# A change to a kernel

A Trainium2 kernel in raw Bass. Each change is traced through the code before it is run; then its result is given, and at the end why.

## The inputs

The reference program's inputs, by name, type and shape:

~~~text
x: float32 [4096, 128]
adj: float32 [4096, 4096]
L0_gnn_kernel: float32 [128, 128]
L0_gnn_bias: float32 [128]
L0_gnn_beta: float32 [4096]
L1_gnn_H_v: float32 [128, 1]
L2_gnn_W: float32 [128, 256]
L2_gnn_b: float32 [128]
L3_gnn_Wq: float32 [128, 128]
L3_gnn_bq: float32 [128]
L3_gnn_Wk: float32 [128, 128]
L3_gnn_bk: float32 [128]
L3_gnn_Wv: float32 [128, 128]
L3_gnn_bv: float32 [128]
L3_gnn_Ws: float32 [128, 128]
L3_gnn_bs: float32 [128]
L3_gnn_Wb: float32 [384, 1]
~~~

## The kernel

This version passes the check below. Parts that the changes do not touch are left out, as marked.

~~~python
from contextlib import ExitStack
import numpy as np
import concourse.bass as bass
from concourse import mybir
F32 = mybir.dt.float32
BF16 = mybir.dt.bfloat16
F16 = mybir.dt.float16
I32 = mybir.dt.int32
ALU = mybir.AluOpType
ACT = mybir.ActivationFunctionType
AX = mybir.AxisListType
P = 128
N = 4096
T = N // P
NB = 8
# ... lines 16 to 19 left out
SEEN = 2 * (NQ - 1)
H = 4
C = P // H
NC = N // P
QC = 4
QW = QC * P
# ... lines 26 to 32 stand in the diff
FLAT = QUADS + 2 * NBUF
ZERO_ROW = NB * P * T * TB
DB = 3
DT = DB * TB
FIXED = (T - DT) // NBUF2 - 1
EARLY = 2 * MQ
EACH = (DB * T - EARLY) // (FIXED * NBUF2)
MOST2 = (T - DT) * NP // NBUF2
# ... lines 41 to 48 left out
def build(nc, x, adj_rows, k0, b0, beta, hv, w2, b2, wq, bq, wkvs, bkvs, wb, out, h1_table, h2_table, kv_table,
          adj_table, mask_table):
    ctx = ExitStack()
    with ctx:
        def sb(name, shape, dt=F32):
            return ctx.enter_context(nc.sbuf_tensor(name, shape, dt))
        def sem(name):
            return ctx.enter_context(nc.semaphore(name))
# ... lines 57 to 63 left out
        ident = sb("ident", [P, P])
# ... lines 65 to 85 left out
        work = sb("work", [P, 30592])
# ... lines 87 to 99 left out
        run = sb("run", [P, TB, T])
        stage = sb("stage", [P, NBUF, QC], I32)
        adj_stage = sb("adj_stage", [P, 2, QC], I32)
        node_flat = sb("node_flat", [P, FLAT * QC], I32)
# ... lines 104 to 114 left out
        step_at = sb("step_at", [P, STEPS])
        step_at2 = sb("step_at2", [P, MOST2])
        steps = sb("steps", [P, 2])
        stepsi = sb("stepsi", [P, 2], I32)
# ... lines 119 to 128 left out
        adj_flat = sb("adj_flat", [P, FLAT * QC], I32)
        pairs = sb("pairs", [P, 2 * NB + 1], I32)
        ring = work[:, 0:4 * 4096].rearrange("p (q m n) -> p q m n", q=NQ, m=MQ)
        selfterm = work[:, 16384:20480].rearrange("p (t f) -> p t f", t=T)
        degp = work[:, 20480:22528].rearrange("p (q n) -> p q n", q=NQ)
        half_sum = work[:, 16384:18432].rearrange("p (m n) -> p m n", m=MQ // 2)
        quarter_sum = work[:, 18432:19456].rearrange("p (m n) -> p m n", m=MQ // 4)
        hbeta = work[:, 19456:19968].rearrange("p (t f) -> p t f", t=TB)
        upd = work[:, 22528:23040].rearrange("p (t f) -> p t f", t=TB)
        inv = work[:, 23040:23044]
        ag = work[:, 29568:30592].rearrange("p (h c n) -> p h c n", h=4, c=HALF)
# ... lines 140 to 160 stand in the diff
        acc = work[:, 25344:29568].rearrange("p (t f) -> p t f", t=T + 1)
        acc3 = work[:, 25344:29700].rearrange("p (t h c) -> p t h c", t=T + 1, h=H)
        fin = work[:, 8704:12800].rearrange("p (v t f) -> p v t f", v=4, t=FT)
        qT = work[:, 20480:24704]
        xr = h_sb
        rden3 = work[:, 29700:29700 + H * T].rearrange("p (t h) -> p t h", h=H)
        zed3 = work[:, 29956:29956 + T]
        xz = h_wide[:, :, P:P + 1]
        prodw = work[:, 6656:7680].rearrange("p (t f) -> p t f", t=FT)
        ps = ctx.enter_context(nc.psum_tensor("ps", [P, 8, 512], F32))
# ... lines 171 to 192 left out
        staged2 = sem("staged2")
        ag_full = [sem(f"ag_full{h}") for h in range(4)]
        ag_stored = [sem(f"ag_stored{h}") for h in range(4)]
        qv_ready = sem("qv_ready")
        qv_done = sem("qv_done")
# ... lines 198 to 205 stand in the diff
        mean_done = sem("mean_done")
        lgT_ready = sem("lgT_ready")
        lg_done = sem("lg_done")
        mx_ready = {k: sem(f"mx_ready{k}") for k in (1, 3)}
        e_ready = {k: sem(f"e_ready{k}") for k in (1, 3)}
# ... lines 211 to 213 left out
        eT_outd = sem("eT_outd")
# ... lines 215 to 217 left out
        cap_ready = sem("cap_ready")
        mk_ready = sem("mk_ready")
        mk_free = sem("mk_free")
        mk_stored = [sem(f"mk_stored{b}") for b in range(NBUF)]
# ... lines 222 to 226 left out
        oT_out = sem("oT_out")
        o_done = sem("o_done")
# ... lines 229 to 251 left out
        slot_summed = [sem(f"slot_summed{q}") for q in range(NQ)]
        agg_done = sem("agg_done")
        agg_out = sem("agg_out")
        up_done = sem("up_done")
        up_used = sem("up_used")
# ... lines 257 to 263 stand in the diff
            primed += [mx_ready[k], e_ready[k], e_ready[k], al_ready[k], eT_done[k], eT_out[k]]
        link_ln = sem("link_ln")
        link_up = sem("link_up")
        link_m = sem("link_m")
        link_u = sem("link_u")
# ... lines 269 to 271 left out
        def wait(eng, s, value):
            if isinstance(value, int) and value <= 0:
                return
            eng.wait_ge(s, value)
        def settle(eng):
            eng.nop(nofuse=True)
        def each_tile(eng, body, n=T):
            for b in range(TB):
                body(b, b)
            with eng.Fori(1, n // TB) as i:
                for b in range(TB):
                    body(TB * i + b, b)
        def overlapped(eng, head, tail, lead=1, n=T):
# ... lines 285 to 289 left out
            with eng.Fori(1, n // TB - 1) as i:
# ... lines 291 to 297 left out
        def rows_stored(eng, k, t, b):
            wait(eng, row_stored[b], 4 * T * (k - 1) + 4 * (t - b))
        def wide_row(v):
            return v.rearrange("p (a f) -> p a f", a=1).to_broadcast([P, FT, P])
        class Quad:
            def __init__(self, turn, b, bufs=NBUF):
                self.turn, self.b, self.q, self.bufs = turn + b // bufs, b % bufs, bufs * turn + b, bufs
# ... lines 305 to 312 stand in the diff
            return last
        def sparse_quads(eng, body, beside=None, between=None):
            for turn in range(FIXED):
                for b in range(NBUF2):
                    body(Quad(turn, b, NBUF2))
                    if beside:
                        beside(turn * NBUF2 + b)
            if between:
                between()
            last = eng.value_load(stepsi[0:1, 1:2], min_val=FIXED + 1, max_val=MOST2)
            with eng.Fori(FIXED, last) as i:
                for b in range(NBUF2):
                    body(Quad(i, b, NBUF2))
            return last
        def first_sparse(eng):
            return eng.value_load(bounds[0:1, DT:DT + 1], min_val=DT, max_val=DT * NP)
# ... lines 329 to 340 stand in the diff
            def __init__(self, dve, s, per, turn=0):
                self.dve, self.s, self.per, self.base, self.n = dve, s, per, per * turn, 0
            def __call__(self, ins):
                self.n += 1
                assert self.n <= self.per
# ... lines 346 to 348 left out
            def end(self):
# ... lines 350 to 354 left out
        def _(sp):
# ... lines 356 to 395 left out
            def adj_read(eng, k, q):
                if k == 3:
                    eng.wait_ge(s_read, H * q + 1)
                else:
                    s, n = {1: (lgT_ready, 1), 2: (pv_done[2], 2)}[k]
                    eng.wait_ge(s, q + n)
            def load_adj(k):
                begin = first_sparse(sp) if k == 2 else 0
                bufs = BUFS[k]
                def load_index(g):
                    sp.dma_start(stage[:, g.b, :], node_flat[:, bass.ds(QC * g.q, QC)]).then_inc(ac_full[k][g.b], 16)
                def load(g):
                    q, b = g.q + begin, g.b
                    if k == 3:
                        t = quad_value(sp, quad_tile, q, T)
                        sp.dma_start(mk[:, b, :], mask_table[bass.ds(q * P, P), :]).then_inc(ac_full[k][b], 16)
                        sp.dma_start(qs[:, b, :], qT[:, bass.ds(t * P, P)]).then_inc(ac_full[k][b], 16)
                        return
                    sp.dma_start(ac[:, b, :, :], adj_table[bass.ds(q * P + P, P), :]
                                 .rearrange("p (c n) -> p c n", c=QC)).then_inc(ac_full[k][b], 16)
                def store_mask(g):
                    sp.wait_ge(mk_ready, g.q + 3)
                    settle(sp)
                    sp.dma_start(mask_table[bass.ds(g.q * P, P), :], mk[:, g.b, :]).then_inc(mk_stored[g.b], 16)
                def mask_stored(g):
                    sp.wait_ge(mk_stored[g.b], 16 * (g.turn + 1))
                    settle(sp)
                    sp.sem_inc(mk_free, 1)
                def step(g):
                    adj_read(sp, k, g.q)
                    if k != 2:
                        load_index(g.ahead(bufs - 1))
                    load(g.ahead(bufs - 1))
                    if k == 1:
                        store_mask(g)
                        mask_stored(g)
                for b in range(bufs - 1):
                    load(Quad(0, b, bufs))
                steps = sparse_quads(sp, step) if k == 2 else each_quad(sp, step)
                if k == 1:
                    end = Quad(steps, 0)
                    sp.wait_ge(mk_ready, end.q + 3)
                    for n in range(NBUF - 1):
                        sp.dma_start(mask_table[bass.ds((end.q + n) * P, P), :], mk[:, 0, :]).then_inc(mk_all, 16)
# ... lines 440 to 446 stand in the diff
            last = sp.value_load(pairs[0:1, 2 * NB:2 * NB + 1], min_val=1, max_val=QUADS // 2)
            for n in range(BEHIND):
                sp.dma_start(adj_table[bass.ds(last * (2 * P) + (n + 3) * P, P), :].rearrange("p (c n) -> p c n", c=QC),
                             zeros[:, :].rearrange("p (a n) -> p a n", a=1).to_broadcast([P, QC, P])).then_inc(pads, 16)
            store_rows(1)
            sp.wait_ge(tables_ready, 1)
            sp.wait_ge(pads, 16 * (5 + BEHIND))
            sp.wait_ge(ag_all, 1)
            load_adj(1)
            sp.wait_ge(link_e[1], 1)
            for b in range(NBUF - 1):
                sp.wait_ge(hg_full[1][b], 16 * QC * (Quad(0, b).turn + 1))
            for q in range(NQ):
                sp.dma_start(ring2[:, q, :, :], block_rows(0, q)).then_inc(slot_full[q], 16)
            store_rows(2)
            load_adj(2)
            store_rows(3)
            sp.wait_ge(post_done[3], T + 1)
            sp.wait_ge(q_out, T)
            load_adj(3)
# ... lines 467 to 472 left out
        def _(pool):
# ... lines 474 to 481 left out
            nc.gpsimd.iota(step_at[:, :], [[NBUF, STEPS]], 0, 0, True).then_inc(iotas, 1)
            nc.gpsimd.iota(step_at2[:, :], [[NBUF2, MOST2]], 0, 0, True).then_inc(iotas, 1)
# ... lines 484 to 490 left out
            nc.gpsimd.memset(ident[:, :], 0.0).then_inc(cst, 1)
# ... lines 492 to 495 left out
            nc.gpsimd.affine_select(out=ident[:, :], in_=ident[:, :], compare_op=ALU.not_equal, fill=1.0,
# ... lines 497 to 511 left out
            def place_quad(i, n):
                nc.gpsimd.tensor_copy(adj_stage[:, n, :], adj_flat[:, bass.ds(2 * QC * i + QC * n, QC)]).then_inc(adj_staged, 1)
# ... lines 514 to 535 left out
            with pool.Fori(0, 2 * NB) as n:
                pool.wait_ge(list_read, 2 * n + 4)
                settle(pool)
                first = pool.value_load(pairs[0:1, bass.ds(n, 1)], min_val=0, max_val=QUADS // 2)
                end = pool.value_load(pairs[0:1, bass.ds(n + 1, 1)], min_val=1, max_val=QUADS // 2)
                with pool.Fori(first, end) as i:
                    gather_pair(i)
            last = pool.value_load(pairs[0:1, 2 * NB:2 * NB + 1], min_val=1, max_val=QUADS // 2)
            gather_pair(last)
            half_gathered(last + 1, 3)
            store_half(last, 3)
            for h in range(3):
                pool.wait_ge(ag_stored[h], 16 * last + 32)
                settle(pool)
            pool.wait_ge(ag_stored[3], 16 * last + 32)
            settle(pool)
            pool.sem_inc(ag_all, 1)
            def gather_nodes(k):
                rows, table = {1: (hg1, h1_table), 2: (hg2, h2_table), 3: (kvg, kv_table)}[k]
                begin = first_sparse(pool) if k == 2 else 0
                bufs = BUFS[k]
                firsts = {1: NBUF - 1, 2: NBUF2, 3: NBUF - 1}
                def place_index(g):
                    nc.gpsimd.tensor_copy(stage[:, g.b, :], node_flat[:, bass.ds(QC * (g.q + begin), QC)]).then_inc(first_staged, 1)
                def gather(g):
                    b = g.b
                    if isinstance(g.q, int) and g.q < firsts[k]:
                        pool.wait_ge(first_staged, sum(firsts[n] for n in range(1, k)) + b + 1)
# ... lines 564 to 570 stand in the diff
                            out=rows[:, b, c, :], out_offset=None, in_=table,
                            in_offset=bass.IndirectOffsetOnAxis(ap=stage[:, b, c:c + 1], axis=0)).then_inc(hg_full[k][b], 16)
                def step(g):
                    pool.wait_ge(pv_done[k], g.q + 2)
                    gather(g.ahead(bufs - 1))
# ... lines 576 to 588 stand in the diff
                    settle(pool)
            pool.wait_ge(pads, 16 * (5 + BEHIND))
            gather_nodes(1)
            gather_nodes(2)
            pool.wait_ge(link_e[2], T // FT)
# ... lines 594 to 596 left out
        def _(act):
# ... lines 598 to 658 left out
            grown, nbest, alpha, part = (sm[:, 3 + NBUF * n:3 + NBUF * n + NBUF] for n in range(1, 5))
            def exps1(g):
# ... lines 661 to 664 left out
                nc.scalar.activation(alpha[:, b:b + 1], grown[:, b:b + 1], ACT.Exp).then_inc(al_ready[1], 1)
                nc.scalar.activation(e1[:, b % 2, :], ps[:, b % 2, :], ACT.Exp, bias=nbest[:, b:b + 1],
                                     accum_out=part[:, b:b + 1]).then_inc(e_ready[1], 1)
            def mask1(g):
                act.wait_ge(mk_free, g.q + 1)
                nc.scalar.activation(mk[:, g.b, :], ps[:, g.b % 2, :], ACT.Relu, bias=half_neg[:, 0:1],
                                     scale=-1.0).then_inc(mk_ready, 1)
            def turned1(g):
                act.wait_ge(eT_done[1], g.q + 2)
                act.wait_ge(pv_done[1], g.q + 2)
                nc.scalar.activation(eT[:, :, 0, :], ps[:, 3, :].rearrange("p (c n) -> p c n", c=QC),
# ... lines 676 to 682 left out
            exps1(Quad(0, 0))
            mask1(Quad(0, 0))
            each_quad(act, step1)
# ... lines 686 to 700 left out
            grown3, nbest3, alpha3, part3 = (sm[:, NBUF * H * (n + 1):NBUF * H * (n + 2)].rearrange("p (b h) -> p b h", b=NBUF)
# ... lines 702 to 713 left out
            def turned3(g, c):
                act.wait_ge(eT_done[3], QC * g.q + c + 2)
                act.wait_ge(pv_done[3], g.q + 2)
                nc.scalar.activation(eT[:, c, :, :], ps[:, 5, :].rearrange("p (h n) -> p h n", h=H),
                                     ACT.Copy).then_inc(eT_out[3], 1)
            def outputs3(g):
                act.wait_ge(pv_done[3], g.q + 3)
                act.wait_ge(o_done, g.q + 1)
                nc.scalar.activation(outT[:, :], ps[:, 7, 0:P], ACT.Copy).then_inc(oT_out, 1)
            def step3(g):
# ... lines 724 to 731 left out
            keys(Quad(0, 0))
            keys(Quad(0, 1))
            exps3(Quad(0, 0), range(H))
            rescale(Quad(0, 0))
            turned3(Quad(0, 0), 0)
            keys(Quad(0, 2))
            exps3(Quad(0, 1), (0,))
            each_quad(act, step3)
# ... lines 740 to 754 left out
        def _(dve):
# ... lines 756 to 760 left out
            def moments(k, count):
                if count is not None:
# ... lines 763 to 768 left out
                link(nc.vector.tensor_tensor(d, d, d, ALU.mult))
                link(nc.vector.tensor_scalar(a, a, 1.0 / P, EPS, ALU.mult, ALU.add))
                link(nc.vector.scalar_tensor_tensor(v, d, 0.25, a, ALU.mult, ALU.add))
# ... lines 772 to 775 left out
                link(nc.vector.scalar_tensor_tensor(nmean[:, :], a, -0.5, rstd[:, :], ALU.mult, ALU.mult))
                link(nc.vector.tensor_copy(lnw[:, 1, :], rstd[:, :]))
                link.end()
                nc.vector.tensor_copy(lnw[:, 0, :], nmean[:, :]).then_inc(ln_ready, 1)
            def node_terms(k):
                def score(t, b):
                    dve.wait_ge(ht_ready[1], t + 1)
                    wait(dve, post_done[1], t)
                    nc.vector.tensor_tensor_reduce(out=junk, in0=h_t[:, b, 0:P], in1=hv_bc[:, :], scale=1.0,
                                                   scalar=0.0, op0=ALU.mult, op1=ALU.add,
                                                   accum_out=h_t[:, b, P:P + 1]).then_inc(post_done[1], 1)
                def products(t, b):
# ... lines 788 to 791 left out
                    if k == 2:
                        nc.vector.tensor_copy(h_sb[:, t, :], ps[:, bank, P:2 * P])
                        ins = nc.vector.tensor_tensor(acc[:, t, :], ps[:, bank, 0:P], b2_bc[:, :], ALU.add)
# ... lines 795 to 806 left out
            def place(nb):
# ... lines 808 to 811 left out
                link(nc.vector.tensor_tensor_scan(flat(run), flat(gate), of_tile, 0.0, ALU.mult, ALU.add))
# ... lines 813 to 815 left out
                link(nc.vector.scalar_tensor_tensor(flat(pos), flat(flag), -2.0 * N, flat(pos), ALU.mult, ALU.add))
# ... lines 817 to 828 left out
                link(nc.vector.tensor_tensor_scan(ends4[:, :], ones[:, 0:TB], quads[:, :], last_end[:, 0:1],
                                                  ALU.mult, ALU.add))
                nc.vector.tensor_copy(ends[:, bass.ds(nb * TB + 1, TB)], ends4[:, :])
                link(nc.vector.tensor_copy(bounds[:, bass.ds(nb * TB + 1, TB)], ends4[:, :]))
                link(nc.vector.tensor_scalar(pairs[:, bass.ds(2 * nb + 1, 2)], bounds[:, bass.ds(nb * TB + 2, TB // 2, step=2)], 1,
                                             None, ALU.logical_shift_right))
                link.end()
            def code(nb, j):
# ... lines 837 to 844 left out
                nc.vector.tensor_tensor(coded[:, b, 0, :, :], coded[:, b, 1, :, :], iota_r[:, :]
                                        .rearrange("p (a m) -> p a m", a=1).to_broadcast([P, NC, T]), ALU.mult).then_inc(coded_ready, 1)
# ... lines 847 to 849 left out
            def lists(nb, j):
                n = nb * TB + j
                link = Link(dve, link_l, 1, n)
                begin = dve.value_load(bounds[0:1, bass.ds(n, 1)], min_val=0, max_val=QUADS - NP)
                place = bass.ds(QC * begin, NC)
# ... lines 855 to 858 left out
                nc.vector.scalar_tensor_tensor(idxf[:, 0, :], got, -0.5 * N, there, ALU.add, ALU.mult)
                link(nc.vector.scalar_tensor_tensor(idxf[:, 1, :], got, row0[:, bass.ds(n, 1)], there, ALU.add, ALU.mult))
                nc.vector.tensor_scalar(node_flat[:, place], idxf[:, 0, :], float(N), None, ALU.add)
                nc.vector.tensor_scalar(adj_flat[:, place], idxf[:, 1, :], float(TB), float(ZERO_ROW), ALU.mult,
                                        ALU.add).then_inc(list_read, 1)
                link.end()
            def number_quads():
# ... lines 866 to 871 left out
                link(nc.vector.tensor_tensor(qcmp[:, :, :], ends_in, qcmp[:, :, :], ALU.mult))
# ... lines 873 to 876 left out
                for n, (v, table) in enumerate(((tile, quad_tile), (first, quad_first))):
                    if n:
                        dve.wait_ge(qv_done, n)
                    for c in range(3):
                        ins = nc.vector.tensor_scalar(qdiag[:, c, :], ident[:, :], v[:, c:c + 1], None, ALU.mult)
# ... lines 882 to 884 left out
                link(nc.vector.tensor_scalar(cap[:, :], quad_first[:, :], LOW - HIGH, HIGH, ALU.mult, ALU.add))
# ... lines 886 to 888 left out
                nc.vector.tensor_reduce(steps[:, 0:1], step_at[:, :], AX.X, ALU.add)
                link(nc.vector.tensor_reduce(steps[:, 1:2], below[:, :], AX.X, ALU.add))
                link.end()
                nc.vector.tensor_copy(stepsi[:, :], steps[:, :]).then_inc(tables_ready, 1)
                dve.wait_ge(tables_ready, 1)
            def reduce_slot(nb, q):
# ... lines 895 to 904 left out
                link.end()
                nc.vector.tensor_tensor(degp[:, q, :], quarter_sum[:, 0, :], quarter_sum[:, 1, :],
                                        ALU.add).then_inc(slot_summed[q], 1)
            def update(nb):
# ... lines 909 to 915 left out
                for j in range(TB):
                    ins = nc.vector.scalar_tensor_tensor(upd[:, j, :], got[:, j, :], inv[:, j:j + 1],
                                                         x_sb[:, nb * TB + j, :], ALU.mult, ALU.add)
# ... lines 919 to 922 left out
                link.end()
                row_stats(1, nb)
            def block0(nb, last):
                for q in range(NQ):
                    reduce_slot(nb, q)
                    if last is not None:
                        if q == 0:
                            place(last)
                        else:
                            list_quarters(last, q - 1)
                        code(last, q)
                        if q > 1:
                            lists(last, q - 2)
# ... lines 936 to 939 left out
                if last is not None:
                    list_quarters(last, TB - 1)
                    lists(last, TB - 2)
                    lists(last, TB - 1)
# ... lines 944 to 953 left out
            link(nc.vector.tensor_tensor(halves, ident[:, 0:2 * NC], ident[:, 2 * NC:4 * NC], ALU.add))
            nc.vector.tensor_tensor(sel[:, :], halves[:, 0:NC], halves[:, NC:2 * NC], ALU.add)
            link(nc.vector.tensor_scalar(row0[:, :], row0[:, :], 0.5 * N * TB, 1.0 / TB, ALU.add, ALU.mult))
            link.end()
# ... lines 958 to 980 left out
            want = sm[:, 0:1]
            best, grown, nbest, alpha, part = (sm[:, 3 + NBUF * n:3 + NBUF * n + NBUF] for n in range(5))
            def logits(g):
                q, b = g.q, g.b
                adj_loaded(dve, 1, g)
                nodes_gathered(dve, 1, g)
                dve.wait_ge(lgT_ready, q + 1)
                wait(dve, lg_done, q)
                link = Link(dve, link_a, 1, q)
                link(nc.vector.tensor_scalar(neg, ac[:, b, :, :].rearrange("p c n -> p (c n)"), 0.0, NEG,
# ... lines 991 to 997 stand in the diff
                q, b = g.q, g.b
                old = best[:, (b - 1) % NBUF:(b - 1) % NBUF + 1]
                capped = cap[:, bass.ds(q, 1)]
                dve.wait_ge(lg_done, q + 2)
                link = Link(dve, link_m, 2, q)
                link(nc.vector.tensor_reduce(want, ps[:, b % 2, :], AX.X, ALU.max))
                link(nc.vector.scalar_tensor_tensor(best[:, b:b + 1], old, capped, want, ALU.min, ALU.max))
                link.end()
                nc.vector.scalar_tensor_tensor(grown[:, b:b + 1], old, capped, best[:, b:b + 1], ALU.min, ALU.subtract)
                nc.vector.tensor_scalar(nbest[:, b:b + 1], best[:, b:b + 1], -1.0, None, ALU.mult).then_inc(mx_ready[1], 1)
            def add_up(g):
                q, b = g.q, g.b
                t = quad_value(dve, quad_tile, q, T)
                total = totals[:, bass.ds(t, 1), :].rearrange("p t a -> p (t a)")
                dve.wait_ge(al_ready[1], q + 2)
                dve.wait_ge(e_ready[1], q + 3)
                settle(dve)
# ... lines 1015 to 1021 stand in the diff
            def finish1():
                link = Link(dve, link_e[1], 1 + GROUPS)
                def update(i):
                    for t in range(FT * i, FT * i + FT):
                        ins = nc.vector.scalar_tensor_tensor(x_sb[:, t, :], acc[:, t, :], rden[:, t, :], x_sb[:, t, :],
                                                             ALU.mult, ALU.add)
# ... lines 1028 to 1034 left out
                link.end()
# ... lines 1036 to 1040 left out
            nc.vector.tensor_scalar(hmean, ps[:, 6, 0:P], 1.0 / N, None, ALU.mult).then_inc(post_done[1], 1)
            dve.wait_ge(post_done[1], T + 1)
            nc.vector.memset(sm[:, 3:3 + NBUF], 0.0)
            nc.vector.memset(totals[:, :, :], 1.0)
            nc.vector.tensor_copy(acc, hmean.rearrange("p (a f) -> p a f", a=1)
                                  .to_broadcast([P, T + 1, P])).then_inc(state_reset[1], 1)
            dve.wait_ge(state_reset[1], 2)
            logits(Quad(0, 0))
            maxima(Quad(0, 0))
            logits(Quad(0, 1))
            end = Quad(each_quad(dve, step1), 0)
            dve.wait_ge(e_ready[1], end.q + 3)
# ... lines 1053 to 1057 left out
            def step2(g):
                q, b = g.q, g.b
                t = quad_value(dve, quad_tile, q + begin2, T)
                ahead = g.ahead(NBUF2)
                nodes_gathered(dve, 2, g)
                settle(dve)
                nc.vector.tensor_copy(stage[:, b, :], node_flat[:, bass.ds(QC * (ahead.q + begin2), QC)]).then_inc(staged2, 1)
                dve.wait_ge(pv_done[2], q + 3)
                settle(dve)
                nc.vector.tensor_tensor(acc[:, t, :], acc[:, t, :], ps[:, b, 0:P], ALU.add).then_inc(pv_read[2], 1)
# ... lines 1068 to 1072 left out
            link.end()
            for n, rows in enumerate((wkvs_sb, bkvs_bc)):
                ins = nc.vector.tensor_tensor_reduce(out=junks[:, n, :], in0=rows[:, 2 * P:3 * P], in1=wb_bc[:, P:2 * P], scale=1.0,
                                                     scalar=0.0, op0=ALU.mult, op1=ALU.add,
                                                     accum_out=rows[:, 3 * P:3 * P + 1])
            ins.then_inc(wb_ready, 1)
            nc.vector.memset(acc[:, T:T + 1, :], 0.0).then_inc(state_reset[2], 1)
            dve.wait_ge(state_reset[2], 2)
            begin2 = first_sparse(dve)
            def add_block(nb):
                rows = acc[:, TB * nb:TB * nb + TB, :]
# ... lines 1084 to 1091 left out
            sparse_quads(dve, step2, dense_added, lambda: add_block(DB - 1))
            dve.wait_ge(dense_read, DB)
            with dve.Fori(0, T // FT) as i:
# ... lines 1095 to 1097 left out
                link(nc.vector.scalar_tensor_tensor(xs, acc[:, tiles, :], 0.0, xs, ALU.max, ALU.add))
                link.end()
# ... lines 1100 to 1104 left out
            node_terms(3)
            best3, grown3, nbest3, alpha3, part3, capped3 = (
                sm[:, NBUF * H * (n + 1):NBUF * H * (n + 2)].rearrange("p (b h) -> p b h", b=NBUF) for n in range(6))
            per_head = (lambda v, n: v.rearrange("p (h a) -> p h a", a=1).to_broadcast([P, H, n]))
            def scores(g):
# ... lines 1110 to 1116 stand in the diff
                    settle(dve)
                    nc.vector.tensor_tensor_reduce(out=e[:, b % 2, h, :], in0=ps[:, 1 + h, :], in1=mk[:, b, :], scale=1.0,
                                                   scalar=capped3[:, b, h:h + 1], op0=ALU.subtract, op1=ALU.max,
                                                   accum_out=best3[:, b, h:h + 1]).then_inc(s_read, 1)
            def maxima3(g):
# ... lines 1122 to 1125 left out
                nc.vector.tensor_scalar(nbest3[:, b, :], best3[:, b, :], -SCALE, None, ALU.mult).then_inc(mx_ready[3], 1)
                nc.vector.tensor_scalar(capped3[:, (b + 1) % NBUF, :], best3[:, b, :], cap[:, bass.ds(q + 1, 1)], None,
                                        ALU.min).then_inc(cap_ready, 1)
            def turned3(g, c):
                dve.wait_ge(eT_done[3], QC * g.q + c + 2)
                dve.wait_ge(pv_done[3], g.q + 2)
                nc.vector.tensor_copy(eT[:, c, :, :], ps[:, 6, :].rearrange("p (h n) -> p h n", h=H)).then_inc(eT_outd, 1)
            def add_up3(g):
# ... lines 1134 to 1141 left out
                link(nc.vector.tensor_tensor(heads, heads, per_head(alpha3[:, b, :], C + 1), ALU.mult))
                link.end()
                nc.vector.tensor_tensor(total, total, part3[:, b, :], ALU.add)
                dve.wait_ge(o_done, q + 2)
# ... lines 1146 to 1150 left out
            def finish3():
# ... lines 1152 to 1156 left out
                def outputs(i):
                    tiles = slice(FT * i, FT * i + FT)
                    sums = zeds(i).rearrange("p (t a) -> p t a", a=1)
                    link(nc.vector.tensor_tensor(out_of(i).rearrange("p t (c h) -> p t h c", h=H),
                                                 acc3[:, tiles, :, 0:C],
                                                 rden3[:, tiles, :].rearrange("p t (h a) -> p t h a", a=1)
                                                 .to_broadcast([P, FT, H, C]), ALU.mult))
                    link(nc.vector.tensor_tensor(prodw, out_of(i), wide_row(wb_bc[:, 0:P]), ALU.mult))
# ... lines 1165 to 1177 left out
                def blend_tiles(i):
                    dve.wait_ge(gate_ready, i + 1)
                    for j in range(FT):
                        t = FT * i + j
                        ins = nc.vector.scalar_tensor_tensor(x_sb[:, t, :], fin[:, i, j, :], zed3[:, t:t + 1], x_sb[:, t, :],
                                                             ALU.mult, ALU.add)
# ... lines 1184 to 1192 left out
                link.end()
            def step3(g):
# ... lines 1195 to 1199 left out
            nc.vector.memset(sm[:, NBUF * H:2 * NBUF * H], 0.0)
            dve.wait_ge(state_reset[3], 2)
            nc.vector.memset(acc3[:, :, :, C:C + 1], 1.0).then_inc(state_reset[3], 1)
            dve.wait_ge(state_reset[3], 3)
            nc.vector.tensor_scalar(capped3[:, 0, :], best3[:, NBUF - 1, :], cap[:, 0:1], None, ALU.min).then_inc(cap_ready, 1)
            nc.vector.memset(qT[:, T * P:(T + 1) * P], 0.0).then_inc(post_done[3], 1)
            dve.wait_ge(post_done[3], T)
# ... lines 1207 to 1217 stand in the diff
        @block.tensor
        def _(pe):
            mm = nc.tensor.matmul
            pe.wait_ge(cst, 5)
            pe.wait_ge(iotas, 13)
            pe.wait_ge(ld, 16 * NLD)
            def project(k):
                def add_rows(t, b):
                    pe.wait_ge(ht_ready[1], t + 1)
                    mm(ps[:, 6, 0:P], ones[:, :], h_t[:, b, 0:P], start=isinstance(t, int) and t == 0,
                       stop=False).then_inc(mean_done, 1)
                def turn(t, b):
                    pe.wait_ge(ht_ready[k], t + 1)
                    wait(pe, hT_ready, T * (k - 2) + t - 1)
                    nc.tensor.transpose(ps[:, b % 2, 0:P], h_t[:, b, 0:P], ident[:, :]).then_inc(tr_done, 1)
                def multiply(t, b):
# ... lines 1234 to 1236 left out
                    if k == 2:
                        ins = mm(ps[:, bank, 0:2 * P], rows, w2_sb[:, :, :].rearrange("p a o -> p (a o)"), start=True, stop=True)
                    else:
                        wait(pe, q_out, t - 1)
                        pe.wait_ge(wb_ready, 1)
                        mm(ps[:, bank, 0:3 * P + 1], rows, wkvs_sb[:, :], start=True, stop=True)
                        ins = mm(ps[:, bank + 2, 0:P], wq_sb[:, :], rows, start=True, stop=True)
# ... lines 1244 to 1246 left out
                else:
                    overlapped(pe, turn, multiply)
            def places(nb):
# ... lines 1250 to 1252 left out
                mm(ps[:, 5, 128:256], tri[:, :], flags, start=True, stop=True)
                mm(ps[:, 5, 256:384], ones_b[:, :], flags, start=True, stop=True).then_inc(place_done, 1)
            def a_list(nb, j):
# ... lines 1256 to 1258 left out
                for m in range(T):
                    g = m % 4
                    ins = mm(ps[NC * g:NC * g + NC, 7 if j % 2 else 3, 0:P], coded[:, j % 2, 0, :, m], onehot[:, j % 2, :, m],
                             start=(m < 4), stop=(m >= T - 4))
                ins.then_inc(list_done, 1)
            def fold(nb, j):
                pe.wait_ge(list_out, nb * TB + j + 1)
                mm(ps[:, 7 if j % 2 else 3, P:P + NC], quarters[:, j % 2, :], sel[:, :], start=True, stop=True).then_inc(fold_done, 1)
            def block0(nb, last):
                pe.wait_ge(agg_out, 1 + nb)
                if last is not None:
                    places(last)
                for q in range(NQ):
                    pe.wait_ge(slot_full[q], 16 * (nb + 1))
                    for m in range(MQ):
                        ins = mm(ps[:, 0, :], h_sb[:, q * MQ + m, :], ring[:, q, m, :],
# ... lines 1275 to 1277 left out
                    else:
                        pe.wait_ge(hbeta_ready, nb + 1)
                        for j in range(TB):
                            ins = mm(ps[:, 0, j * P:(j + 1) * P], hbeta[:, j, :], ident[:, :], start=False, stop=(j == TB - 1))
                        ins.then_inc(agg_done, 1)
                    if last is not None:
                        if q:
                            fold(last, q - 1)
                        if q < NQ - 1:
                            a_list(last, q)
                for q in range(NQ):
                    pe.wait_ge(slot_summed[q], nb + 1)
                for j in range(TB):
                    for q in range(NQ):
                        ins = mm(ps[:, 6, j:j + 1], degp[:, q, j * P:(j + 1) * P], ones[:, 0:1],
                                 start=(q == 0), stop=(q == NQ - 1))
                ins.then_inc(deg_done, 1)
                if last is not None:
                    a_list(last, NQ - 1)
                pe.wait_ge(up_used, 1 + nb)
                pe.wait_ge(agg_out, nb + 2)
                for j in range(TB):
                    ins = mm(ps[:, 1, j * P:(j + 1) * P], aggT[:, j * P:(j + 1) * P], k0_sb[:, :], start=True, stop=True)
                ins.then_inc(up_done, 1)
                if last is not None:
                    fold(last, NQ - 1)
# ... lines 1304 to 1314 left out
            mm(ps[:, 6, 0:P], zeros[:, :], ident[:, :], start=False, stop=True).then_inc(mean_done, 1)
            for n in range(2):
# ... lines 1317 to 1319 left out
                mm(ps[:, 1, 0:3 * P], ones[:, :], qdiag[:, :, :].rearrange("p c n -> p (c n)"), start=True,
                   stop=True).then_inc(qv_done, 1)
            pe.wait_ge(tables_ready, 1)
            def logits(g):
                q, b = g.q, g.b
# ... lines 1325 to 1331 stand in the diff
                pe.wait_ge(e_ready[1], q + 3)
                pe.wait_ge(eT_out[1], q + 1)
                for c in range(QC):
                    ins = nc.tensor.transpose(ps[:, 3, c * P:(c + 1) * P], e1[:, b % 2, c * P:(c + 1) * P], ident[:, :])
                ins.then_inc(eT_done[1], 1)
                logits(g.ahead(1))
                pe.wait_ge(eT_out[1], q + 2)
# ... lines 1339 to 1345 stand in the diff
            project(2)
            pe.wait_ge(post_done[2], T)
            def neighbours(g):
                q, b = g.q, g.b
                adj_loaded(pe, 2, g)
                nodes_gathered(pe, 2, g)
                pe.wait_ge(pv_read[2], q + 1)
                for c in range(QC):
                    ins = mm(ps[:, b, 0:P], ac[:, b, c, :], hg2[:, b, c, :], start=(c == 0), stop=(c == QC - 1))
                ins.then_inc(pv_done[2], 1)
            def dense(u):
# ... lines 1357 to 1360 left out
                ins = mm(ps[:, 4 + nb, :], h_sb[:, m, :], ring2[:, q, m % MQ, :], start=(m == 0), stop=(m == T - 1))
# ... lines 1362 to 1365 left out
            def turn_block(nb):
                pe.wait_ge(agg_out, NB + nb + 2)
                pe.wait_ge(dense_read, nb)
                for j in range(TB):
                    ins = nc.tensor.transpose(ps[:, 7, j * P:(j + 1) * P], aggT2[:, j * P:(j + 1) * P], ident[:, :])
# ... lines 1371 to 1376 left out
                    dense(EARLY + EACH * j + n)
            for u in range(EARLY):
                dense(u)
            sparse_quads(pe, neighbours, dense_part, lambda: turn_block(DB - 1))
            project(3)
# ... lines 1382 to 1395 stand in the diff
                    rows = slice(C * h, C * h + C)
                    mm(ps[:, 1 + h, :], qs[rows, b, :], kT[rows, :], start=True, stop=True).then_inc(s_done, 1)
            def turn_exps(g, chunks):
                q, b = g.q, g.b
                pe.wait_ge(e_ready[3], H * q + H + 2)
                for c in chunks:
                    pe.wait_ge(eT_outd if c % 2 else eT_out[3], 2 * q + c // 2 + 1)
                    for h in range(H):
                        ins = nc.tensor.transpose(ps[:, 5 + c % 2, h * P:(h + 1) * P], e[:, b % 2, h, c * P:(c + 1) * P],
                                                  ident[:, :])
                    ins.then_inc(eT_done[3], 1)
            def values(g):
                q, b = g.q, g.b
                pe.wait_ge(pv_read[3], q + 2)
                for c in range(QC):
                    pe.wait_ge(eT_outd if c % 2 else eT_out[3], 2 * q + c // 2 + 2)
                    for h in range(H):
                        ins = mm(ps[C * h:C * h + C, 7, 0:P], kvg[:, b, c, P + C * h:P + C * h + C], eT[:, c, h, :],
                                 start=(c == 0), stop=(c == QC - 1))
                ins.then_inc(pv_done[3], 1)
            def turn_outputs(g):
                pe.wait_ge(oT_out, g.q + 2)
                pe.wait_ge(pv_read[3], g.q + 2)
                nc.tensor.transpose(ps[:, 7, P:2 * P], outT[:, :], ident[:, :]).then_inc(o_done, 1)
            def step3(g):
                turn_exps(g, (2, 3))
                scores(g.ahead(2))
                values(g)
# ... lines 1424 to 1435 stand in the diff
    i = {n: np.asarray(v) for n, v in inputs.items()}
    blocks = i["adj"].reshape(NB, TB, P, T, P).transpose(0, 4, 3, 1, 2).reshape(ZERO_ROW, P)
    blocks = np.concatenate([blocks, np.zeros((P, P), blocks.dtype)])
    arrays = {
        "x": i["x"], "adj_rows": blocks,
# ... lines 1441 to 1459 left out
~~~

## The check

Each version is built for the chip and then run in the instruction-level simulator with its race detector on. The run must end, and the outputs must be finite and agree with the reference within bounds. A version can fail by a data race, a semaphore race, a deadlock, NaN or inf, wrong values, a read of memory that it has not written, or a refusal by the build. The simulator fills memory that was never written with NaN and refuses most reads of bytes that still belong to an earlier tile.

## Change 1, to the kernel above

~~~diff
--- before.py
+++ after.py
@@ -26,7 +26,7 @@
 HALF = QC // 2
 NP = N // QW
 QUADS = T * NP
-NBUF = 4
+NBUF = 6
 NBUF2 = 4
 STEPS = -(-QUADS // NBUF)
 BEHIND = 2 * (NBUF - 1)
@@ -140,21 +140,22 @@
         onehot = work[:, 23048:27144].bitcast(F16).rearrange("p (b s m) -> p b s m", b=2, s=P)
         coded = work[:, 27144:29192].bitcast(F16).rearrange("p (b v c m) -> p b v c m", b=2, v=2, c=NC)
         quarters = work[:, 29192:29448].rearrange("p (b s) -> p b s", b=2)
-        ac = work[:, 0:2048].rearrange("p (b c n) -> p b c n", b=NBUF, c=QC)
-        hg1 = work[:, 2048:4112].rearrange("p (b c f) -> p b c f", b=NBUF, c=QC)
-        hg2 = work[:, 2048:4096].rearrange("p (b c f) -> p b c f", b=NBUF, c=QC)
-        kvg = work[:, 2048:6144].rearrange("p (b c f) -> p b c f", b=NBUF, c=QC)
-        neg = work[:, 6144:6656]
-        lgT = work[:, 6656:8704].rearrange("p (b c n) -> p b c n", b=NBUF, c=QC)
+        ac = work[:, 0:3072].rearrange("p (b c n) -> p b c n", b=NBUF, c=QC)
+        hg1 = work[:, 3072:6168].rearrange("p (b c f) -> p b c f", b=NBUF, c=QC)
+        hg2 = work[:, 2048:4096].rearrange("p (b c f) -> p b c f", b=NBUF2, c=QC)
+        kvg = work[:, 0:6144].rearrange("p (b c f) -> p b c f", b=NBUF, c=QC)
+        neg = work[:, 6168:6680]
+        lgT = work[:, 6680:7704].rearrange("p (b c n) -> p b c n", b=2, c=QC)
         e = work[:, 8704:12800].rearrange("p (b h m) -> p b h m", b=2, h=H)
         e1 = e[:, :, 0, :]
         eT = work[:, 12800:14848].rearrange("p (c h n) -> p c h n", c=QC, h=H)
         kT = work[:, 14848:15360]
         ring2 = work[:, 4112:4112 + 4 * 4096].rearrange("p (q m n) -> p q m n", q=NQ, m=MQ)
         aggT2 = work[:, 20496:20496 + BW]
-        outT, hmean, sm = (work[:, 15360 + P * n:15360 + P * n + P] for n in range(3))
-        qs = work[:, 16384:16896].rearrange("p (b n) -> p b n", b=NBUF)
-        mk = work[:, 16896:17920].bitcast(BF16).rearrange("p (b n) -> p b n", b=NBUF)
+        outT, hmean = (work[:, 15360 + P * n:15360 + P * n + P] for n in range(2))
+        sm = work[:, 15616:16384]
+        qs = work[:, 16384:17152].rearrange("p (b n) -> p b n", b=NBUF)
+        mk = work[:, 17152:18688].bitcast(BF16).rearrange("p (b n) -> p b n", b=NBUF)
         junks = work[:, 24704:24960].rearrange("p (n f) -> p n f", n=2)
         junk = junks[:, 0, :]
         kvrow = work[:, 6656:7680].rearrange("p (b f) -> p b f", b=TB)
@@ -198,8 +199,9 @@
         tables_ready = sem("tables_ready")
         row_stored = [sem(f"row_stored{b}") for b in range(TB)]
         q_out = sem("q_out")
-        ac_full = {k: [sem(f"ac_full{k}_{b}") for b in range(NBUF)] for k in (1, 2, 3)}
-        hg_full = {k: [sem(f"hg_full{k}_{b}") for b in range(NBUF)] for k in (1, 2, 3)}
+        ac_full, hg_full = ({k: [sem(f"{name}{k}_{b}") for b in range(n)] for k, n in ((1, NBUF), (2, NBUF2))}
+                            for name in ("ac_full", "hg_full"))
+        ac_full[3], hg_full[3] = ac_full[1], hg_full[1]
         link_a = sem("link_a")
         link_e = {k: sem(f"link_e{k}") for k in (1, 2, 3)}
         state_reset = {k: sem(f"state_reset{k}") for k in (1, 2, 3)}
@@ -257,7 +259,7 @@
         deg_done = sem("deg_done")
         primed = [flag_ready, flag_ready, slot_seen, agg_out, up_used, up_done, deg_done, place_read,
                   list_read, list_read, list_done, list_done, kT_done, kT_out, s_done, s_read,
-                  oT_out, o_done, lgT_ready, lg_done, cap_ready, eT_outd, mk_ready, mk_ready, mk_free, mk_free, mk_free, mk_free]
+                  oT_out, o_done, lgT_ready, lg_done, cap_ready, eT_outd, mk_ready, mk_ready] + [mk_free] * NBUF
         for k in (1, 2, 3):
             primed += [pv_done[k], pv_done[k], pv_read[k], pv_read[k], state_reset[k]]
         for k in (1, 3):
@@ -305,8 +307,10 @@
             def ahead(self, n):
                 turn = self.turn + (self.b + n) // self.bufs if (self.b + n) // self.bufs else self.turn
                 return Quad(turn, (self.b + n) % self.bufs, self.bufs)
-        def each_quad(eng, body):
-            last = eng.value_load(stepsi[0:1, 0:1], min_val=1, max_val=STEPS)
+        def turns_of(eng):
+            return eng.value_load(stepsi[0:1, 0:1], min_val=1, max_val=STEPS)
+        def each_quad(eng, body, last=None):
+            last = turns_of(eng) if last is None else last
             with eng.Fori(0, last) as i:
                 for b in range(NBUF):
                     body(Quad(i, b))
@@ -329,12 +333,16 @@
         def quad_of_unit(u):
             return -(-(u + 1 - EARLY) // EACH) - 1
         BUFS = {1: NBUF, 2: NBUF2, 3: NBUF}
-        def adj_loaded(eng, k, g):
+        def loads_of_layer_1(g, turns):
+            return turns + (1 if g.b < NBUF - 1 else 0)
+        def adj_loaded(eng, k, g, turns=None):
             parts = {1: 2, 2: 1, 3: 3}[k]
             copied = 16 if k != 2 and g.b < NBUF - 1 else 0
-            eng.wait_ge(ac_full[k][g.b], 16 * parts * (g.turn + 1) - copied)
-        def nodes_gathered(eng, k, g):
-            eng.wait_ge(hg_full[k][g.b], 16 * QC * (g.turn + 1))
+            done = 32 * loads_of_layer_1(g, turns) - copied if k == 3 else 0
+            eng.wait_ge(ac_full[k][g.b], 16 * parts * (g.turn + 1) - copied + done)
+        def nodes_gathered(eng, k, g, turns=None):
+            done = 16 * QC * loads_of_layer_1(g, turns) if k == 3 else 0
+            eng.wait_ge(hg_full[k][g.b], 16 * QC * (g.turn + 1) + done)
         def quad_value(eng, table, q, most):
             return eng.value_load(table[0:1, bass.ds(q, 1)], min_val=0, max_val=most)
         class Link:
@@ -440,7 +448,7 @@
                     sp.wait_ge(mk_all, 16 * (NBUF - 1))
                     settle(sp)
                 for b in range(bufs - 1):
-                    adj_loaded(sp, k, Quad(steps, b, bufs))
+                    adj_loaded(sp, k, Quad(steps, b, bufs), steps)
                     settle(sp)
             sp.wait_ge(list_read, T + 2)
             settle(sp)
@@ -564,7 +572,7 @@
                     elif k == 2:
                         pool.wait_ge(staged2, g.q - firsts[2] + 1)
                     else:
-                        adj_loaded(pool, k, g)
+                        adj_loaded(pool, k, g, turns)
                     settle(pool)
                     for c in range(QC):
                         nc.gpsimd.indirect_dma_start(
@@ -576,13 +584,14 @@
                 for b in range(firsts[k]):
                     place_index(Quad(0, b, bufs))
                 pool.wait_ge(tables_ready, 1)
+                turns = turns_of(pool)
                 for b in range(TB):
                     pool.wait_ge(row_stored[b], 4 * T * k)
                 for b in range(bufs - 1):
                     gather(Quad(0, b, bufs))
-                steps = sparse_quads(pool, step) if k == 2 else each_quad(pool, step)
+                steps = sparse_quads(pool, step) if k == 2 else each_quad(pool, step, turns)
                 for b in range(bufs - 1):
-                    nodes_gathered(pool, k, Quad(steps, b, bufs))
+                    nodes_gathered(pool, k, Quad(steps, b, bufs), turns)
                     settle(pool)
                 if k == 2:
                     pool.wait_ge(staged2, bufs * steps)
@@ -991,7 +1000,7 @@
                                              ALU.is_equal, ALU.mult))
                 link.end()
                 for c in range(QC):
-                    ins = nc.vector.scalar_tensor_tensor(lgT[:, b, c, :], ac[:, b, c, :], hg1[:, b, c, P:P + 1],
+                    ins = nc.vector.scalar_tensor_tensor(lgT[:, b % 2, c, :], ac[:, b, c, :], hg1[:, b, c, P:P + 1],
                                                          neg[:, c * P:(c + 1) * P], ALU.mult, ALU.add)
                 ins.then_inc(lgT_ready, 1)
             def maxima(g):
@@ -1015,7 +1024,7 @@
                 nc.vector.scalar_tensor_tensor(total, total, alpha[:, b:b + 1], part[:, b:b + 1], ALU.mult, ALU.add)
                 dve.wait_ge(pv_done[1], q + 3)
                 settle(dve)
-                nc.vector.scalar_tensor_tensor(acc[:, t, :], acc[:, t, :], alpha[:, b:b + 1], ps[:, 4 + b, 0:P], ALU.mult,
+                nc.vector.scalar_tensor_tensor(acc[:, t, :], acc[:, t, :], alpha[:, b:b + 1], ps[:, 4 + b % 4, 0:P], ALU.mult,
                                                ALU.add).then_inc(pv_read[1], 1)
                 dve.wait_ge(pv_read[1], q + 3)
                 settle(dve)
@@ -1110,7 +1119,7 @@
                 q, b = g.q, g.b
                 if not isinstance(q, int):
                     dve.wait_ge(eT_done[3], QC * q - QC + 1)
-                adj_loaded(dve, 3, g)
+                adj_loaded(dve, 3, g, turns3)
                 dve.wait_ge(cap_ready, q + 2)
                 for h in range(H):
                     dve.wait_ge(s_done, H * q + h + 2)
@@ -1207,11 +1216,12 @@
             for i in range(GROUPS):
                 tiles = slice(FT * i, FT * i + FT)
                 nc.vector.tensor_tensor(x_sb[:, tiles, :], x_sb[:, tiles, :], xr[:, tiles, :], ALU.add).then_inc(xs_ready, 1)
+            turns3 = turns_of(dve)
             for b in range(2):
                 scores(Quad(0, b))
                 maxima3(Quad(0, b))
             turned3(Quad(0, 0), 1)
-            end = Quad(each_quad(dve, step3), 0)
+            end = Quad(each_quad(dve, step3, turns3), 0)
             dve.wait_ge(e_ready[3], H * end.q + H + 3)
             settle(dve)
             finish3()
@@ -1325,7 +1335,7 @@
                 pe.wait_ge(lgT_ready, q + 2)
                 pe.wait_ge(mk_ready, q + 1)
                 for c in range(QC):
-                    ins = nc.tensor.transpose(ps[:, b % 2, c * P:(c + 1) * P], lgT[:, b, c, :], ident[:, :])
+                    ins = nc.tensor.transpose(ps[:, b % 2, c * P:(c + 1) * P], lgT[:, b % 2, c, :], ident[:, :])
                 ins.then_inc(lg_done, 1)
             def step1(g):
                 q, b = g.q, g.b
@@ -1339,7 +1349,7 @@
                 pe.wait_ge(pv_read[1], q + 1)
                 nodes_gathered(pe, 1, g)
                 for c in range(QC):
-                    ins = mm(ps[:, 4 + b, 0:P], eT[:, c, 0, :], hg1[:, b, c, 0:P], start=(c == 0), stop=(c == QC - 1))
+                    ins = mm(ps[:, 4 + b % 4, 0:P], eT[:, c, 0, :], hg1[:, b, c, 0:P], start=(c == 0), stop=(c == QC - 1))
                 ins.then_inc(pv_done[1], 1)
             logits(Quad(0, 0))
             each_quad(pe, step1)
@@ -1382,14 +1392,14 @@
             pe.wait_ge(post_done[3], T)
             def turn_rows(g):
                 q, b = g.q, g.b
-                nodes_gathered(pe, 3, g)
+                nodes_gathered(pe, 3, g, turns3)
                 pe.wait_ge(kT_out, q + 1)
                 for c in range(QC):
                     ins = nc.tensor.transpose(ps[:, 0, c * P:(c + 1) * P], kvg[:, b, c, 0:P], ident[:, :])
                 ins.then_inc(kT_done, 1)
             def scores(g):
                 q, b = g.q, g.b
-                adj_loaded(pe, 3, g)
+                adj_loaded(pe, 3, g, turns3)
                 pe.wait_ge(kT_out, q + 2)
                 pe.wait_ge(s_read, H * q + 1)
                 for h in range(H):
@@ -1424,12 +1434,13 @@
                 turn_exps(g.ahead(1), (0, 1))
                 turn_rows(g.ahead(3))
                 turn_outputs(g)
+            turns3 = turns_of(pe)
             for b in range(2):
                 turn_rows(Quad(0, b))
                 scores(Quad(0, b))
             turn_rows(Quad(0, 2))
             turn_exps(Quad(0, 0), (0, 1))
-            each_quad(pe, step3)
+            each_quad(pe, step3, turns3)
 def kernel(**inputs):
     import concourse.bacc as bacc
     from concourse.bass_utils import run_bass_kernel_spmd
~~~

### Trace

1. Hunks, in order.
 - `NBUF = 6`: resizes `stage`, `node_flat`, `adj_flat`, `step_at`, `mk_stored`, `BEHIND`, `STEPS`, `FLAT`.
 - `work` views: `ac`, `hg1`, `kvg`, `neg`, `lgT`, `sm`, `qs`, `mk` get new ranges; `hg2` keeps 2048:4096 with `NBUF2`; `ring2` stays at 4112.
 - Semaphores: `ac_full[3]` and `hg_full[3]` become those of layer 1.
 - `primed`: `mk_free` six times.
 - `turns_of`, and `each_quad` with an optional `last`.
 - `adj_loaded`, `nodes_gathered`: an offset `done` for k = 3.
 - Call sites on SP, Pool, DVE and PE pass the turns.
 - `lgT[:, b % 2]` on DVE and PE; `ps[:, 4 + b % 4]` on PE and DVE.

2. Constants. T = 32, NP = 8, QUADS = 256, so STEPS = 43, FLAT = 268, BEHIND = 10. Up to 43·6 = 258 quads run, and five more are fetched ahead, to index 262, inside FLAT. Adjacency fetches go to row q + 1 with q at most total + 9; zero pads end at 2·last + 12, which is at least total + 11. The DRAM table shapes are left out.

3. View sizes. `ac` 6·4·128 = 3072; `hg1` 6·4·129 = 3096, hence 3072:6168; `neg` 512; `lgT` 2·4·128 = 1024; `hg2` 4·4·128 = 2048; `kvg` 6·4·256 = 6144; `qs` 768; `mk` 6·512 bf16 = 1536 words. All agree. For `sm`, layer 3 reaches 24·7 = 168 columns, which the old 128 could not hold; 768 can. Layer 1 reaches 33.

4. Shared counts. On `ac_full[1][b]`, b < 5 gets 16 from the prologue and 32 for each of turns 1 to last: 32(last + 1) − 16. The offset `32 * loads_of_layer_1(g, turns) - copied` gives that. Slot 5 gets 32·last, with `copied` 0, which also matches. `hg_full` gets 64(last + 1) for b < 5 and 64·last for b = 5, as written. For k = 3 the prologue gives 32 = 48 − 16, so the first wait is right too. `turns` on Pool is loaded after `tables_ready` and before the first `gather`; `turns3` is assigned before its first call on DVE and PE.

5. Does `lgT` survive two slots? DVE writes quad q after `wait(dve, lg_done, q)`; with one priming, that means quads to q − 2 were transposed. Six is even, so b % 2 follows q % 2 across the turn. The writer is two quads behind the slot's last reader, so nothing is overwritten.

6. PSUM banks for b = 0..5 are 4, 5, 6, 7, 4, 5, then 4 again. The shortest reuse is q = 4 to q = 6. PE waits `pv_read[1]` at q + 1 = 7; two primings leave five increments, quads 0 to 4, so bank 4 was read. While PE writes q = 6 in bank 4, DVE can be reading only q = 5 in bank 5. The Trainium skill's page on PSUM makes same-bank access by two engines an error; here `pe.wait_ge(pv_read[1], q + 1)` excludes it.

7. Slot reuse at distance five. `ac`: `adj_read` waits `lgT_ready` at q + 1, so quad q − 1 has been consumed. `hg1`: Pool waits `pv_done[1]` at q + 2, so PE has finished q − 1, whose slot ahead(5) takes. `mk`: `act.wait_ge(mk_free, g.q + 1)` with six primings means quads to q − 6 are stored. Layer 3's `qs` and `mk` rest on `s_read` at 4q + 1. All four hold.

8. `kvg` now begins at 0, over layer 2's `ac`. Could a late adjacency load land on gathered rows? Pool waits `row_stored[b]` at `4 * T * k` with k = 3. Those stores come from `store_rows(3)`, which SP issues after `load_adj(2)`, whose tail waits `adj_loaded` for the trailing slots. The chain is complete.

9. `hg1` against `ring2`. `ring2` is `work[:, 4112:4112 + 4 * 4096]`, formerly just past the end of `hg1` at 4112. Now `hg1` ends at 6168. Slot b occupies 3072 + 516b: slot 2 is 4104:4620, slot 3 is 4620:5136, slot 4 is 5136:5652, slot 5 is 5652:6168. From element 4112, slots 2 to 5 lie under `ring2`'s q = 0 part, 4112:8208. Who orders the two writers?

10. Pool's tail in layer 1: `step(g)` does `gather(g.ahead(bufs - 1))`. With last = L, the prologue gathers turn 0, b = 0..4. In turn 0, b = 0 fetches b = 5; b = 1 fetches turn 1, b = 0. In a middle turn i, b = 3 fetches turn i + 1, b = 2. In turn L − 1, b = 1..5 fetch turn L, b = 0..4. These five are never used for a sum, yet their DMAs write `hg1`. Their completion is `hg_full[1][b]` at 64(L + 1).

11. SP before the ring load:
 `sp.wait_ge(link_e[1], 1)`, then
 `sp.wait_ge(hg_full[1][b], 16 * QC * (Quad(0, b).turn + 1))`.
 `Quad(0, b)` with b < 6 has turn 0, so the wait is for 64, met by the prologue gather. It says nothing about turn L. Was it needed earlier? With the old `hg1` ending at 4112 the ranges were disjoint, so a weak wait cost nothing.

12. Does `link_e[1]` supply the order? It belongs to DVE's `Link(dve, link_e[1], 1 + GROUPS)` in `finish1`, after `step1`'s loop and `dve.wait_ge(e_ready[1], end.q + 3)`. DVE's `logits` waits `nodes_gathered`, and the priming of quads 0 and 1 indicates a lead of two, so at most trailing slots 0 and 1 are covered. PE's value product waits only for quad g itself. Nothing printed makes DVE wait for trailing slots 2, 3 and 4. The body of DVE's `step1` and the lines just after its loop are left out.

13. Does SP's own tail supply it? `adj_loaded(sp, 1, Quad(steps, b), steps)` waits the index and adjacency loads, which are the gathers' inputs and not their results. `mk_all` concerns mask stores. Pool alone waits `nodes_gathered(pool, k, Quad(steps, b, bufs), turns)`, and SP takes no signal from Pool between that and the ring loads.

14. Timing: the gather into slot 4 of turn L is released by `pv_done[1]` at q + 2 for the last quad, hence only after the quad before it. It is then four indirect DMAs. The Trainium skill's DMA page says nothing orders DMAs but the completion semaphore, and that a DMA's fixed cost is about 2 µs. SP can issue `ring2` while those writes are open: two DMA writes to 4112:5652 without an order.

15. Weighing. Counts, banks, slots and the `kvg` move hold. The fault met is the trailing layer-1 gathers in `hg1` slots 2 to 4 against the `ring2` load, with SP's wait at the turn-0 value. If the late gather landed last, the dense blocks would also be wrong, but the race detector meets the unordered writes first. Some doubt remains from the left-out DVE lines. A data race is expected.

Verdict before the run: it fails with a data race (chance of passing: 23 in 100).

### Result

The version failed with a data race.

~~~text
RaceCondition: Single-core race (core 0)
WRITE(work) without proper synchronization with prior op WRITE(work) that updates hg_full1_2 to 528, but this WRITE only waited on hg_full1_2 >= 512. Both are SDMA packets (numbered per (queue, engine) ring, over the whole run, in the order their producers registered them): prior is packets on SWDGE queue 0 (qPoolDynamic) engines 0,1,2,3,4,5,6,7,8,9,10,11,12,13,14,15 (#494 on engine 0); current is packets on HWDGE queue of SP (qSPDynamicHW) engines 0,1,2,3,4,5,6,7,8,9,10,11,12,13,14,15 (#249 on engine 0): different DMA queues, and nothing but a waited semaphore orders packets across queues. Re [cut]
Prior Instruction I-1946 :  PL DMACopy out=[dt.float32@work_set+4104:[[30592, 128], [1, 129]]] in=[dt.float32@h1_table_set:[[129, 4097], [1, 129]], dt.int32@stage_set+8:[[24, 128], [1, 1]], R[Pool_last_index_1944]] queue=qPoolDynamic mode=Copy oob_is_err=True cce_op=AluOpType.bypass single_packet=False ant_dge_precooked=False  update:S[hg_full1_2]+=16
Current Instruction I-552 :  SP DMACopy wait:S[hg_full1_4]>=64 out=[dt.float32@work_set+4112:[[30592, 128], [1, 4096]]] in=[dt.float32@in_adj_rows_set:[[16384, 128], [1, 4096]]] queue=qSPDynamicHW mode=Copy oob_is_err=True cce_op=AluOpType.bypass single_packet=False ant_dge_precooked=True  update:S[slot_full0]+=16
~~~

## Trying a fix

Steps 9 to 11 found this: Pool's write at `work` 4104 is `hg1` slot 2, and its first increment after 512 gives 528. SP's write at 4112 is `ring2`; its printed wait for 64 covers only turn 0. SP needs the count of turn `last` for every trailing slot.

~~~diff
--- before.py
+++ after.py
@@ -463,6 +463,8 @@
             load_adj(1)
             sp.wait_ge(link_e[1], 1)
+            turns1 = turns_of(sp)
             for b in range(NBUF - 1):
-                sp.wait_ge(hg_full[1][b], 16 * QC * (Quad(0, b).turn + 1))
+                nodes_gathered(sp, 1, Quad(turns1, b))
+                settle(sp)
             for q in range(NQ):
                 sp.dma_start(ring2[:, q, :, :], block_rows(0, q)).then_inc(slot_full[q], 16)
~~~

SP now waits for 64(L + 1) on slots 0 to 4, which the prologue and L later gathers supply exactly, so no deadlock follows. Slot 5 is consumed before `finish1`. Layer 3 adds to these semaphores only after Pool's own tail wait. The risks are one more register load on SP and a second fault that this race hid, in the shared counts or moved views of layer 3; both look smaller than the fault cured. Chance of passing: 80 in 100.

The patched version passed the check.

The run confirms that SP's wait at turn L closes the reported race and that the new waits end; the patched version was not run on a chip. The patch cures the fault by real order. It gives up only the overlap of the `ring2` load with the trailing gathers. The try's "SP needs the count of turn `last` for every trailing slot" asks for too much: slots 0 and 1 of `hg1` end at 4104, below `ring2` at 4112, so of the trailing slots only 2 to 4 lie under this load. The forecast's "Slot 5 is consumed before `finish1`" rests partly on left-out lines of DVE's `step1`. The printed code shows no other place to mend.

## Why change 1 failed

The rule that decides is in the message and on the Trainium skill's DMA page: across queues only a waited semaphore orders two writes. SP inherits some order from DVE through `link_e[1]`, which by step 12 reaches at most trailing slots 0 and 1; the message shows that it stops short of the trailing gather into slot 2. Before the change `hg1` ended where `ring2` begins, and disjoint ranges made the weak wait harmless. A chip is exposed too, since a late gather could overwrite loaded adjacency; not run.

The trace in hindsight. The forecast was right, and by the real cause. Steps 9 to 11 decided it, and they hold.

Two false remarks. Step 5: "The writer is two quads behind the slot's last reader". The writer, at quad q, is two ahead of the last reader, q − 2; the slot still holds. Step 13 calls the adjacency loads the gathers' inputs; a gather reads the table and the index in `stage`, while the adjacency goes to `ac`. Its conclusion, that SP's tail does not wait for the gathers' results, stands.

Step 12 rested on left-out lines of DVE's `step1`. The result settles its doubt for slot 2: only 512 had been waited on. The pass of the patched version supports the closings of steps 4 to 8 in the simulator.

To carry over. When buffers are deepened and views of one work tensor move, recheck every neighbouring view that a later phase loads, and ask whether its wait covers the unused trailing prefetches (turn L) or just the first turn, having been harmless merely because the ranges were disjoint.
